# Query, key and value projections of the edge phase recast as split float32r products, with the split operands placed over the node-phase input buffer

A Trainium2 kernel in raw Bass, reviewed for correctness before it was run.

## The reference

~~~python
import numpy as np
import jax
import jax.numpy as jnp
def _softmax(x, axis=-1):
    return jax.nn.softmax(x, axis=axis)
def _gelu(x):
    return jax.nn.gelu(x, approximate=True)
def _silu(x):
    return jax.nn.silu(x)
def _sigmoid(x):
    return jax.nn.sigmoid(x)
def _layernorm(x, axis=-1, eps=1e-05):
    m = jnp.mean(x, axis=axis, keepdims=True)
    v = jnp.var(x, axis=axis, keepdims=True)
    return (x - m) / jnp.sqrt(v + eps)
def _scatter_add(tgt, idx, src, axis=0):
    return tgt.at[idx].add(src)
def _segment_sum(src, seg, n):
    return jax.ops.segment_sum(src, seg, n)
kernel_name = 'mk_gnn_resnorm_d2_gnn_r64_eb349b'
def setup_inputs(seed: int=0):
    np.random.seed(seed)
    _w = jnp.asarray
    def _rec_inputs():
        import jax
        import jax.numpy as jnp
        _gk = jax.random.key(seed)
        x = -0.0003713 + 1 * jax.random.normal(jax.random.fold_in(_gk, 1), (50000, 256), jnp.float32)
        src = jax.random.randint(jax.random.fold_in(_gk, 2), (12500,), 0, 50000, jnp.int32)
        dst = jnp.minimum((50000 * jax.random.uniform(jax.random.fold_in(_gk, 3), (12500,)) ** 2.0).astype(jnp.int32), 49999)
        _o = jnp.argsort(dst, stable=True)
        src = src[_o]
        dst = dst[_o]
        edge_attr_64 = -8.4373e-05 + 1.00001 * jax.random.normal(jax.random.fold_in(_gk, 12), (12500, 64), jnp.float32)
        edge_weight = jax.random.uniform(jax.random.fold_in(_gk, 14), (12500,), jnp.float32, 0.0, 0.999998)
        node_type_100 = jax.random.randint(jax.random.fold_in(_gk, 15), (50000,), 0, 100, jnp.int32)
        return (x, src, dst, edge_attr_64, edge_weight, node_type_100)
    x, src, dst, edge_attr_64, edge_weight, node_type_100 = _rec_inputs()
    def _L0_gnn_setup():
        import jax, jax.numpy as jnp
        import numpy as np
        N = 50000
        M = 12500
        H = 8
        DK = 32
        DV = 32
        DE = 256
        INV_SQRT_DK = float(1.0 / np.sqrt(DK))
        key = jax.random.key(seed)
        k0, k1, k2, k3 = jax.random.split(key, 4)
        x = jax.random.normal(k0, (N, DE), dtype=jnp.float32)
        edge_index = jax.random.randint(k1, (2, M), 0, N, dtype=jnp.int64)
        qkv_out = (2 * DK + DV) * H
        W_qkv = jax.random.normal(k2, (qkv_out, DE), dtype=jnp.float32) / np.sqrt(DE).astype(np.float32)
        b_qkv = jnp.zeros((qkv_out,), dtype=jnp.float32)
        W_ff = jax.random.normal(k3, (DE, DV * H), dtype=jnp.float32) / np.sqrt(DV * H).astype(np.float32)
        b_ff = jnp.zeros((DE,), dtype=jnp.float32)
        return {'x': x, 'edge_index': edge_index, 'W_qkv': W_qkv, 'b_qkv': b_qkv, 'W_ff': W_ff, 'b_ff': b_ff}
    _L0_gnn_all = _L0_gnn_setup()
    _L0_gnn_in = {k: v for k, v in _L0_gnn_all.items() if k in ('W_qkv', 'b_qkv', 'W_ff', 'b_ff')}
    del _L0_gnn_all
    def _L1_gnn_setup():
        import jax, jax.numpy as jnp
        import numpy as np
        N = 50000
        E = 12500
        C = 256
        RBF = 64
        NUM_SPECIES = 100
        CUTOFF = 5.0
        key = jax.random.key(seed)
        ks = jax.random.split(key, 10)
        node_z = jax.random.randint(ks[0], (N,), 0, NUM_SPECIES)
        node_feats = jax.random.normal(ks[1], (N, C), dtype=jnp.float32)
        senders = jax.random.randint(ks[2], (E,), 0, N)
        receivers = jnp.sort(jax.random.randint(ks[3], (E,), 0, N))
        edge_weight = jax.random.uniform(ks[4], (E,), dtype=jnp.float32)
        edge_feats = jax.random.normal(ks[5], (E, RBF), dtype=jnp.float32)
        embed_table = jax.random.normal(ks[6], (NUM_SPECIES, C), dtype=jnp.float32)
        lim_dp = float(np.sqrt(6.0 / (RBF + C)))
        W_dist = jax.random.uniform(ks[7], (RBF, C), minval=-lim_dp, maxval=lim_dp, dtype=jnp.float32)
        b_dist = jnp.zeros((C,), dtype=jnp.float32)
        lim_cb = float(np.sqrt(6.0 / (2 * C + C)))
        W_comb = jax.random.uniform(ks[8], (2 * C, C), minval=-lim_cb, maxval=lim_cb, dtype=jnp.float32)
        b_comb = jnp.zeros((C,), dtype=jnp.float32)
        return {'node_z': node_z, 'node_feats': node_feats, 'senders': senders, 'receivers': receivers, 'edge_weight': edge_weight, 'edge_feats': edge_feats, 'embed_table': embed_table, 'W_dist': W_dist, 'b_dist': b_dist, 'W_comb': W_comb, 'b_comb': b_comb}
    _L1_gnn_all = _L1_gnn_setup()
    _L1_gnn_in = {k: v for k, v in _L1_gnn_all.items() if k in ('embed_table', 'W_dist', 'b_dist', 'W_comb', 'b_comb')}
    del _L1_gnn_all
    return {'x': x, 'src': src, 'dst': dst, 'edge_attr_64': edge_attr_64, 'edge_weight': edge_weight, 'node_type_100': node_type_100, 'L0_gnn_W_qkv': _L0_gnn_in['W_qkv'], 'L0_gnn_b_qkv': _L0_gnn_in['b_qkv'], 'L0_gnn_W_ff': _L0_gnn_in['W_ff'], 'L0_gnn_b_ff': _L0_gnn_in['b_ff'], 'L1_gnn_embed_table': _L1_gnn_in['embed_table'], 'L1_gnn_W_dist': _L1_gnn_in['W_dist'], 'L1_gnn_b_dist': _L1_gnn_in['b_dist'], 'L1_gnn_W_comb': _L1_gnn_in['W_comb'], 'L1_gnn_b_comb': _L1_gnn_in['b_comb']}
def reference(x, src, dst, edge_attr_64, edge_weight, node_type_100, L0_gnn_W_qkv, L0_gnn_b_qkv, L0_gnn_W_ff, L0_gnn_b_ff, L1_gnn_embed_table, L1_gnn_W_dist, L1_gnn_b_dist, L1_gnn_W_comb, L1_gnn_b_comb):
    import jax
    import jax.numpy as jnp
    def _L0_gnn_ref(x, edge_index, W_qkv, b_qkv, W_ff, b_ff):
        import jax, jax.numpy as jnp
        import numpy as np
        N = 50000
        M = 12500
        H = 8
        DK = 32
        DV = 32
        DE = 256
        INV_SQRT_DK = float(1.0 / np.sqrt(DK))
        senders, receivers = (edge_index[0], edge_index[1])
        qkv = x @ W_qkv.T + b_qkv
        Q = qkv[:, :DK * H].reshape(N, H, DK)
        K = qkv[:, DK * H:2 * DK * H].reshape(N, H, DK)
        V = qkv[:, 2 * DK * H:].reshape(N, H, DV)
        att = jnp.einsum('mhd,mhd->mh', Q[receivers], K[senders]) * INV_SQRT_DK
        seg_max = jax.ops.segment_max(att, receivers, num_segments=N)
        e = jnp.exp(att - jax.lax.stop_gradient(seg_max)[receivers])
        denom = jax.ops.segment_sum(e, receivers, num_segments=N)[receivers]
        attention = jnp.where(denom > 0, e / denom, jnp.zeros_like(e))
        out = jax.ops.segment_sum(attention[:, :, None] * V[senders], receivers, num_segments=N)
        return out.reshape(N, H * DV) @ W_ff.T + b_ff
    def _L1_gnn_ref(node_z, node_feats, senders, receivers, edge_weight, edge_feats, embed_table, W_dist, b_dist, W_comb, b_comb):
        import jax, jax.numpy as jnp
        import numpy as np
        N = 50000
        E = 12500
        C = 256
        RBF = 64
        NUM_SPECIES = 100
        CUTOFF = 5.0
        cut = 0.5 * (jnp.cos(edge_weight * jnp.pi / CUTOFF) + 1.0)
        cut = cut * (edge_weight < CUTOFF).astype(jnp.float32)
        W = (edge_feats @ W_dist + b_dist) * cut[:, None]
        x_j = embed_table[node_z][senders]
        msgs = x_j * W
        agg = jax.ops.segment_sum(msgs, receivers, num_segments=node_feats.shape[0])
        out = jnp.concatenate([node_feats, agg], axis=1) @ W_comb + b_comb
        return out
    edge_index = jnp.stack([src, dst])
    x = _layernorm(x + _L0_gnn_ref(x, edge_index, L0_gnn_W_qkv, L0_gnn_b_qkv, L0_gnn_W_ff, L0_gnn_b_ff), axis=-1)
    x = _layernorm(x + _L1_gnn_ref(node_type_100, x, src, dst, edge_weight, edge_attr_64, L1_gnn_embed_table, L1_gnn_W_dist, L1_gnn_b_dist, L1_gnn_W_comb, L1_gnn_b_comb), axis=-1)
    return x
_drawn_inputs = setup_inputs
def setup_inputs(seed=0):
    import zlib
    import numpy as np
    out = dict(_drawn_inputs(seed))
    spreads = {'L0_gnn_b_qkv': (0.0, 0.296),
     'L0_gnn_b_ff': (0.0, 0.1),
     'L1_gnn_b_dist': (0.0, 0.324),
     'L1_gnn_b_comb': (0.0, 0.1)}
    factors = {'edge_weight': 8.0}
    for name, (base, spread) in spreads.items():
        noise = np.random.default_rng([zlib.crc32(name.encode()), seed]).standard_normal(out[name].shape)
        drawn = base * np.exp(spread * noise) if base else spread * noise
        out[name] = jnp.asarray(drawn.astype(out[name].dtype))
    for name, factor in factors.items():
        out[name] = (out[name] * factor).astype(out[name].dtype)
    return out
~~~

## The kernel before

This version passed the check below.

Parts that the change does not touch are left out, as marked.

~~~python
from contextlib import ExitStack
import concourse.bass as bass
from concourse import mybir
import numpy as np
P = 128
ALU = mybir.AluOpType
ACT = mybir.ActivationFunctionType
AX = mybir.AxisListType
F32 = mybir.dt.float32
BF16 = mybir.dt.bfloat16
I32 = mybir.dt.int32
EPS = 1e-5
FAR = 1.0e30
SKIP = float(1 << 20)
CUTOFF = 5.0
def after(eng, sem, count):
    if not (isinstance(count, int) and count < 1):
        eng.wait_ge(sem, count)
def back(h, par, k, unroll=2):
    return h + (par - k) // unroll, (par - k) % unroll
def build(nc, x, src, dst, attr, weight, ntype, w_qkv, b_qkv, w_ff, b_ff, table, w_dist, b_dist, w_comb, b_comb, out):
    N, D = x.shape
    E, RBF = attr.shape
    SPECIES = table.shape[0]
    DC = D // P
    HD = 32
    HPC = P // HD
    SCALE = float(1.0 / np.sqrt(HD))
    ROWS = 4
    STEP = P * ROWS
    SLOTS = 4
    G = -(-N // STEP)
    REST = N - (G - 1) * STEP
    REST_J = 3
    REST_P = REST // REST_J
    assert REST_P * REST_J == REST and REST_P % 16 == 0 and REST_P <= P and G % 2 == 0
    EB = 2 * P
    B = -(-E // EB)
    T = 2 * B
    FULL_T, REST_E = divmod(E, P)
    CHUNKS = 10
    CHUNK = E // CHUNKS
    assert CHUNK * CHUNKS == E
    assert T == FULL_T + 1 and B % 2 == 1 and T <= P
    ctx = ExitStack()
    def sb(name, shape, dt=F32):
        return ctx.enter_context(nc.sbuf_tensor(name, shape, dt))
    def sem(name):
        return ctx.enter_context(nc.semaphore(name))
    def sems(name):
        return [sem(f"{name}{i}") for i in range(2)]
    ps = ctx.enter_context(nc.psum_tensor("ps", [P, 8, 512], F32))
    def bank(k):
        return ps[:, k, :].rearrange("p (c n) -> p c n", c=2)
    ident = sb("ident", [P, P])
    ones_mean = sb("ones_mean", [P, P])
    head_sum = sb("head_sum", [P, P])
    lane = sb("lane", [P, 1])
    lane_i = sb("lane_i", [P, 1], I32)
    eps_col = sb("eps_col", [P, 1])
    one_col = sb("one_col", [P, 1])
    unsorted = sb("unsorted", [1, 1], I32)
    half_pi = sb("half_pi", [P, 1])
    neg_half = sb("neg_half", [P, ROWS])
    wc = sb("wc", [P, 2 * DC, D])
    wc_mean = sb("wc_mean", [P, 2 * DC])
    w_mix = sb("w_mix", [P, DC, D])
    bc = sb("bc", [P, D])
    bc_mean = sb("bc_mean", [P, 1])
    bff_row = sb("bff_row", [P, D])
    bff_col = sb("bff_col", [P, DC])
    bqkv = sb("bqkv", [P, 3 * DC])
    w_raw = sb("w_raw", [P, 3 * DC + DC, D])
    wT = sb("wT", [P, DC, 4 * D])
    wd = sb("wd", [RBF + 1, D])
    tab = sb("tab", [SPECIES, D])
    tab_res = sb("tab_res", [SPECIES, D])
    tab3 = sb("tab3", [SPECIES, 3, D], BF16)
    rows_i = sb("rows_i", [T, 3, P], I32)
    rows_f = sb("rows_f", [T, 4, P])
    cols = sb("cols", [P, 4, T])
    ct = sb("ct", [P, 4, T])
    ct_i = sb("ct_i", [P, T], I32)
    idx = sb("idx", [P, B, 6], I32)
    src_i = sb("src_i", [P, T], I32)
    cut = sb("cut", [P, B, 2])
    tyf = sb("tyf", [P, T])
    ty_rows = sb("ty_rows", [T, P])
    ty_idx = sb("ty_idx", [P, SLOTS, 1], I32)
    ty = sb("ty", [P, SLOTS, 1], I32)
    xin = sb("xin", [P, SLOTS, ROWS * D])
    zin = sb("zin", [P, 2, ROWS * D])
    zT = sb("zT", [P, 2, DC, ROWS * P])
    stat = sb("stat", [P, SLOTS, ROWS, 6])
    mv = sb("mv", [P, SLOTS, ROWS, 2])
    sd1 = sb("sd1", [P, SLOTS, ROWS])
    r1 = sb("r1", [P, SLOTS, ROWS])
    early = ExitStack()
    pairs_i, pairs_gt, descents = (early.enter_context(nc.sbuf_tensor(*a)) for a in (
        ("pairs_i", [T, 2, P], I32), ("pairs_gt", [T, P], F32), ("descents", [T, 1], F32)))
    dst_chunk, place, less, tied, early_tied = (early.enter_context(nc.sbuf_tensor(n, [P, CHUNK], dt)) for n, dt in (
        ("dst_chunk", I32), ("place", F32), ("less", F32), ("tied", F32), ("early_tied", F32)))
    s_dst, s_src, edge_i, rank_i = (early.enter_context(nc.sbuf_tensor(n, [P, T], I32)) for n in ("s_dst", "s_src", "edge_i", "rank_i"))
    s_wgt, dst_f, edge_f, rank = (early.enter_context(nc.sbuf_tensor(n, [P, T], F32)) for n in ("s_wgt", "dst_f", "edge_f", "rank"))
    part = early.enter_context(nc.sbuf_tensor("part", [P, 1], F32))
    m_rank, m_src, m_dst = (early.enter_context(nc.sbuf_tensor(n, [P, 1], I32)) for n in ("m_rank", "m_src", "m_dst"))
    m_wgt = early.enter_context(nc.sbuf_tensor("m_wgt", [P, 1], F32))
    m_attr = early.enter_context(nc.sbuf_tensor("m_attr", [P, RBF], F32))
    early.close()
    yn = sb("yn", [P, SLOTS, ROWS * D])
    junk = sb("junk", [P, ROWS, D])
    ss = sb("ss", [P, SLOTS, ROWS])
    sd2 = sb("sd2", [P, SLOTS, ROWS])
    r2 = sb("r2", [P, SLOTS, ROWS])
    on = sb("on", [P, SLOTS, ROWS * D])
    idx_b = sb("idx_b", [P, 3, 6], I32)
    cut_b = sb("cut_b", [P, 2, 2])
    xs = sb("xs", [P, 2, 2, D])
    xd = sb("xd", [P, 2, 2, D])
    at = sb("at", [P, 2, 2, RBF])
    atc = sb("atc", [P, 2, RBF + 1])
    dwin = sb("dwin", [P, 2, EB + 1], I32)
    tybc = sb("tybc", [P, 2, EB])
    same = sb("same", [P, 2, EB])
    neg = sb("neg", [P, 2, EB])
    hot = sb("hot", [P, EB], BF16)
    xsT = sb("xsT", [P, 2, EB])
    xdT = sb("xdT", [P, 2, 2, EB])
    qT = sb("qT", [P, 2, EB])
    vT = sb("vT", [P, 2, EB])
    prod = sb("prod", [P, 2, EB])
    atT = sb("atT", [RBF + 1, EB])
    emb = sb("emb", [P, 2, EB])
    msg = sb("msg", [P, 2, EB])
    mx = sb("mx", [P, 2, 2, EB + 1])
    dlt = sb("dlt", [P, 2, EB])
    raw = sb("raw", [P, 2, EB])
    ub = sb("ub", [P, 2, EB])
    resc = sb("resc", [P, 2, EB])
    ex = sb("ex", [P, 2, EB])
    ev = sb("ev", [P, 2, EB])
    den = sb("den", [P, 2, 2, EB])
    num = sb("num", [P, 2, 2, EB])
    agg = sb("agg", [P, 2, 2, EB])
    rd = sb("rd", [P, 2, 2, HPC])
    rdx = sb("rdx", [P, 2, 2, P])
    oT = sb("oT", [P, 2, EB])
    zeT = sb("zeT", [P, 2, EB])
    est = sb("est", [P, 2, 6])
# ... lines 150 to 163 left out
    s_wready = sem("mix_weights_ready")
    s_wtp = sem("weight_transposed")
    s_wtc = sem("weight_copied")
    s_ef = sem("edge_rows_float")
    s_ep = sem("edge_columns_transposed")
# ... lines 169 to 202 left out
    n_tf = sem("type_float")
    n_z = sem("node_z_ready")
    n_tp = sem("node_z_transposed")
    n_tc = sem("node_zT_copied")
    n_y = sem("node_product_ready")
# ... lines 208 to 220 left out
    s_w1 = sem("node_weights_landed")
    e_sci = sem("scatter_indices_copied")
    e_idx = sem("block_indices_copied")
    e_fc = sem("block_columns_copied")
    e_atc = sem("attributes_scaled")
    e_dw = sems("receivers_landed")
    e_tb = sems("types_landed")
    s_tyt = sem("types_transposed")
    s_tyc = sem("types_copied")
    s_tys = sem("types_stored")
    e_hot = sem("onehot_ready")
    e_same = sem("same_receiver_ready")
    e_neg = sem("restart_offset_ready")
    e_xsp = sem("source_rows_transposed")
    e_xdp = sem("receiver_rows_transposed")
    e_xsc = sem("source_rows_copied")
    e_xdc = sem("receiver_rows_copied")
    e_qp = sem("q_product")
    e_kp = sem("k_product")
    e_vp = sem("v_product")
    e_q = sem("q_ready")
    e_v = sem("v_ready")
    e_prod = sem("qk_ready")
    e_attp = sem("scores_ready")
    e_atp = sem("attributes_transposed")
    e_atT = sem("attributes_copied")
    e_embp = sem("embedding_product")
    e_emb = sem("embedding_copied")
    e_wdp = sem("filter_product")
    e_msg = sem("messages_ready")
    e_m0 = sem("maximum_carried")
    e_m = sem("running_maximum_ready")
    e_d = sem("score_minus_maximum")
    e_raw = sem("rescale_exponential")
    e_u = sem("maximum_drop")
# ... lines 256 to 265 left out
    e_o = sem("attention_ready")
    e_ffp = sem("ff_product")
    e_z = sem("edge_z_ready")
    e_zp = sem("edge_z_transposed")
# ... lines 270 to 279 left out
    src_o = nc.dram_tensor("src_o", [E], I32).ap()
    dst_o = nc.dram_tensor("dst_o", [E], I32).ap()
    weight_o = nc.dram_tensor("weight_o", [E], F32).ap()
    attr_o = nc.dram_tensor("attr_o", [E, RBF], F32).ap()
    type_rows = nc.dram_tensor("type_rows", [T * P], F32).ap()
    block = ctx.enter_context(nc.Block())
    x_steps = x[0:(G - 1) * STEP, :].rearrange("(g p j) d -> g p (j d)", p=P, j=ROWS)
    o_steps = out[0:(G - 1) * STEP, :].rearrange("(g p j) d -> g p (j d)", p=P, j=ROWS)
# ... lines 288 to 295 left out
    def node_steps(eng, node, first=0):
        for g in range(first, 2 * SLOTS):
            node(*divmod(g, SLOTS))
        H = (G - 3) // SLOTS
# ... lines 300 to 319 left out
    def _(sp):
# ... lines 321 to 353 left out
        def load(h, q):
            g = SLOTS * h + q
            sp.wait_ge(n_z, g - SLOTS + 1)
            own(sp, s_sp_passed)
            sp.wait_ge(n_tp, 2 * (g - SLOTS + 1))
            if size(g) == (P, ROWS):
                sp.dma_start(xin[:, q, :], x_steps[g]).then_inc(n_x[q], 16)
# ... lines 361 to 375 left out
        LAG = 6
        node_steps(sp, node, first=SLOTS)
        for g in range(G - LAG, G):
            store(*divmod(g, SLOTS))
        def row(a, lo, hi):
            return a[lo:hi].rearrange("(a n) -> a n", a=1)
        def edge_loads(h, par):
            b = 2 * h + par
# ... lines 384 to 419 left out
    def _(pool):
# ... lines 421 to 431 left out
        def move(t, e0):
# ... lines 433 to 440 left out
            for to, a in ((src_o.rearrange("(n a) -> n a", a=1), m_src), (dst_o.rearrange("(n a) -> n a", a=1), m_dst),
                          (weight_o.rearrange("(n a) -> n a", a=1), m_wgt), (attr_o, m_attr)):
                pool.indirect_dma_start(to, bass.IndirectOffsetOnAxis(m_rank[:], 0), a[:], None,
                                        bounds_check=E - 1, oob_is_err=False).then_inc(q_out, 16)
            pool.wait_ge(q_out, 64 * (t + 1))
        pool.wait_ge(o_flag, 1)
# ... lines 447 to 468 left out
        def z_add(h, q):
# ... lines 470 to 475 left out
            bb = bff_row[0:np_, :].rearrange("p (a d) -> p a d", a=1).to_broadcast([np_, nj, D])
            pool.tensor_tensor(z, xx, bb, ALU.add).then_inc(n_z, 1)
        def type_gather(h, q):
            g = SLOTS * h + q
# ... lines 480 to 522 left out
        def drop(h, par):
# ... lines 524 to 526 left out
            after(pool, e_raw, b)
            pool.tensor_tensor(ub[:], mx[:, par, :, 0:EB], mx[:, par, :, 1:EB + 1], ALU.subtract).then_inc(e_u, 1)
        def weigh(h, par):
            b = 2 * h + par
# ... lines 531 to 547 left out
        def scatter(h, par):
# ... lines 549 to 552 left out
            for t in range(2):
                pool.indirect_dma_start(out, bass.IndirectOffsetOnAxis(idx_b[:, 2, 2 * par + t:2 * par + t + 1], 0), oe[:, par, t, :], None,
                                        bounds_check=N - 1, oob_is_err=False).then_inc(e_sc[par], 16)
        def edge(h, par):
            b = 2 * h + par
# ... lines 558 to 577 left out
        L = B // 2
# ... lines 579 to 581 left out
    def _(pe):
        mm = pe.matmul
        pe.wait_ge(s_id, 1)
        pe.wait_ge(s_wchain, 7)
        for k in range(DC):
            last = mm(ps[:, 0, 0:D], ones_mean[:], wc[:, k, :], start=k == 0, stop=k == DC - 1)
        last.then_inc(s_cm, 1)
        pe.wait_ge(o_desc, 1)
        pe.wait_ge(s_hs, 10)
        mm(ps[0:1, 3, 0:1], descents[:], one_col[0:T, :], start=True, stop=True).then_inc(o_sum, 1)
        def x_transposes(h, q):
            g = SLOTS * h + q
            np_, nj = size(g)
            pe.wait_ge(n_x[q], 16 * (h + 1))
            for c in range(DC):
                after(pe, n_tc, 2 * (g - 1))
                for j in range(nj):
                    last = pe.transpose(ps[:, 2 * (q % 2) + c, j * P:j * P + np_],
                                        xin[0:np_, q, j * D + c * P:j * D + (c + 1) * P], ident[0:np_, 0:np_])
                last.then_inc(n_tp, 1)
        def z_product(h, q):
            g = SLOTS * h + q
# ... lines 604 to 606 left out
            for j in range(nj):
                for k in range(DC):
                    last = mm(ps[0:np_, 4 + 2 * (q % 2) + j // 2, (j % 2) * D:(j % 2 + 1) * D],
                              zT[:, q % 2, k, j * P:j * P + np_], w_mix[:, k, :], start=k == 0, stop=k == DC - 1)
                if j % 2 == 1 or j == nj - 1:
                    last.then_inc(n_y, 1)
        def node(h, q):
            hn, qn = back(h, q, -1, SLOTS)
            if inside(SLOTS * hn + qn):
                x_transposes(hn, qn)
            else:
                pe.wait_ge(n_tf, G)
                pe.wait_ge(n_tc, 2 * (G - 1))
                pe.transpose(ps[0:T, 2 * (G % 2), 0:P], tyf[:], ident[:]).then_inc(s_tyt, 1)
            z_product(h, q)
        pe.wait_ge(s_wready, 2)
        x_transposes(0, 0)
        pe.wait_ge(s_ef, 1)
        for k in range(4):
            last = pe.transpose(ps[:, 7, k * T:(k + 1) * T], rows_f[:, k, :], ident[0:T, 0:T])
        last.then_inc(s_ep, 1)
        pe.wait_ge(o_flag, 1)
        pe.wait_ge(s_ec, 1)
        node_steps(pe, node)
        def project(out_bank, weights, moving, done):
            for c in range(2):
                for k in range(DC):
                    last = mm(bank(out_bank)[:, c, :], wT[:, k, weights + c * P:weights + (c + 1) * P], moving[:, k, :],
                              start=k == 0, stop=k == DC - 1)
            last.then_inc(done, 1)
        def edge(h, par):
            b = 2 * h + par
            p1 = 1 - par
            now, one, two = within(b), within(b - 1), within(b - 2)
            if now:
                pe.wait_ge(e_g[par], 64 * (h + 1))
                after(pe, e_emb, b)
                for c in range(DC):
                    for t in range(2):
                        last = pe.transpose(bank(2)[:, c, t * P:(t + 1) * P], xd[:, par, t, c * P:(c + 1) * P], ident[:])
                last.then_inc(e_xdp, 1)
                after(pe, e_z, 2 * (b - 1))
                for c in range(DC):
                    for t in range(2):
                        last = pe.transpose(bank(1)[:, c, t * P:(t + 1) * P], xs[:, par, t, c * P:(c + 1) * P], ident[:])
                last.then_inc(e_xsp, 1)
            if two:
                pe.wait_ge(e_z, 2 * upto(b - 1))
                after(pe, e_atT, upto(b))
                for t in range(2):
                    for c in range(DC):
                        last = pe.transpose(bank(0)[:, t, c * P:(c + 1) * P], zeT[:, c, t * P:(t + 1) * P], ident[:])
                last.then_inc(e_zp, 1)
                pe.wait_ge(e_v, 2 * upto(b))
                for t in range(2):
                    for k in range(DC):
                        last = mm(bank(5)[:, t, :], zeT[:, k, t * P:(t + 1) * P], w_mix[:, k, :], start=k == 0, stop=k == DC - 1)
                last.then_inc(e_mixp, 1)
            if one:
                pe.wait_ge(e_den, 2 * upto(b))
                after(pe, e_o, b - 1)
                for t in range(2):
                    for c in range(DC):
                        o = (2 * t + c) * P
                        last = pe.transpose(ps[:, 7, o:o + P], den[:, p1, c, t * P:(t + 1) * P], ident[:])
                last.then_inc(e_denp, 1)
            if now:
                pe.wait_ge(e_xdc, b + 1)
                after(pe, e_t2, b - 1)
                project(3, 0, xdT[:, par], e_qp)
                pe.wait_ge(e_xsc, b + 1)
                after(pe, e_msg, b)
                project(4, D, xsT, e_kp)
            if one:
                pe.wait_ge(e_rdx, upto(b))
                for c in range(DC):
                    for t in range(2):
                        last = pe.transpose(bank(7)[:, c, t * P:(t + 1) * P], rdx[:, t, c, :], ident[:])
                last.then_inc(e_rdp, 1)
            if now:
                after(pe, e_y, 2 * (b - 1))
                project(5, 2 * D, xsT, e_vp)
                pe.wait_ge(e_atc, 3 * (b + 1))
                after(pe, e_st, b - 1)
                for t in range(2):
                    last = pe.transpose(ps[0:RBF + 1, 0, t * P:(t + 1) * P], atc[:, t, :], ident[:])
                last.then_inc(e_atp, 1)
                pe.wait_ge(e_hot, b + 1)
                for c in range(2):
                    for s in range(3):
                        last = mm(bank(2)[:, c, :], tab3[:, s, c * P:(c + 1) * P], hot[0:SPECIES, :], start=s == 0, stop=s == 2)
                last.then_inc(e_embp, 1)
                pe.wait_ge(e_prod, 2 * (b + 1))
                after(pe, e_d, b)
                for c in range(2):
                    last = mm(bank(6)[:, c, :], head_sum[:], prod[:, c, :], start=True, stop=True)
                last.then_inc(e_attp, 1)
            if one:
                pe.wait_ge(e_o, upto(b))
                project(1, 3 * D, oT, e_ffp)
                pe.wait_ge(e_agg, 2 * upto(b))
                pe.wait_ge(e_q, 2 * upto(b + 1))
                for t in range(2):
                    for k in range(DC):
                        last = mm(bank(3)[:, t, :], agg[:, p1, k, t * P:(t + 1) * P], wc[:, 2 + k, :], start=k == 0, stop=k == DC - 1)
                last.then_inc(e_aggp, 1)
            if now:
                pe.wait_ge(e_atT, b + 1)
                for c in range(2):
                    last = mm(bank(4)[:, c, :], wd[:, c * P:(c + 1) * P], atT[:], start=True, stop=True)
                last.then_inc(e_wdp, 1)
        pe.wait_ge(n_yy, 2 * G)
        pe.wait_ge(s_w, 16 * 6)
        for k in range(DC):
            for r in range(4 * DC):
                pe.transpose(ps[:, 4 + 2 * k + r // 4, (r % 4) * P:(r % 4 + 1) * P],
                             w_raw[:, r, k * P:(k + 1) * P], ident[:]).then_inc(s_wtp, 1)
        pe.wait_ge(s_tyc, 1)
        pe.wait_ge(s_wtc, 4)
        edge_turns(pe, edge)
    @block.scalar
    def _(act):
        def zT_copy(h, q):
            g = SLOTS * h + q
            for c in range(DC):
                act.wait_ge(n_tp, 2 * g + c + 1)
                after(act, n_y, 2 * (g - 1))
                act.activation(zT[:, q % 2, c, :], ps[:, 2 * (q % 2) + c, :], ACT.Identity, bias=bff_col[:, c:c + 1]).then_inc(n_tc, 1)
        def std1(h, q):
            g = SLOTS * h + q
            np_, nj = size(g)
            act.wait_ge(n_mv, g + 1)
            after(act, n_r1, g - SLOTS + 1)
            act.activation(sd1[0:np_, q, 0:nj], mv[0:np_, q, 0:nj, 1], ACT.Sqrt, bias=eps_col[0:np_, :]).then_inc(n_s1, 1)
        def squares(h, q):
            g = SLOTS * h + q
# ... lines 743 to 753 left out
        def final(h, q):
# ... lines 755 to 758 left out
            for j in range(2):
                last = act.activation(on[0:np_, q, j * D:(j + 1) * D], yn[0:np_, q, j * D:(j + 1) * D], ACT.Copy,
                                      scale=r2[0:np_, q, j:j + 1])
            last.then_inc(n_oa, 1)
        def node(h, q):
# ... lines 764 to 769 left out
            if not inside(g + 1):
                act.wait_ge(s_tyt, 1)
                act.activation(ty_rows[:], ps[0:T, 2 * (G % 2), 0:P], ACT.Copy).then_inc(s_tyc, 1)
            squares(h, q)
        act.wait_ge(s_w1, 16 * 4)
        zT_copy(0, 0)
        act.wait_ge(s_echain, 7)
        act.activation(ct[:, 3, :], ct[:, 2, :], ACT.Sin, bias=half_pi[:], scale=-float(np.pi) / CUTOFF).then_inc(s_sin, 1)
        std1(0, 0)
        node_steps(act, node)
        final(*divmod(G - 1, SLOTS))
        def edge(h, par):
            b = 2 * h + par
            p2 = par
            h3, p3 = back(h, par, 3)
            last = isinstance(b, int) and b == B - 1
            if within(b):
                act.wait_ge(e_xdp, b + 1)
                after(act, e_z, 2 * (b - 1))
                act.activation(xdT[:, par].rearrange("p c n -> p (c n)"), ps[:, 2, :], ACT.Copy).then_inc(e_xdc, 1)
                act.wait_ge(e_xsp, b + 1)
                after(act, e_vp, b)
                act.activation(xsT[:].rearrange("p c n -> p (c n)"), ps[:, 1, :], ACT.Copy).then_inc(e_xsc, 1)
                act.wait_ge(e_at[par], 16 * (h + (2 if last else 1)))
                act.wait_ge(e_fc, b + 1)
                after(act, e_atp, b)
                for t in range(2):
                    act.activation(atc[:, t, 0:RBF], at[:, par, t, :], ACT.Copy, scale=cut_b[:, par, t:t + 1]).then_inc(e_atc, 1)
                act.activation(atc[:, :, RBF], cut_b[:, par, 0:2], ACT.Copy).then_inc(e_atc, 1)
            if within(b - 1):
                act.wait_ge(e_rd, upto(b))
                after(act, e_rdp, upto(b - 1))
                act.activation(rdx[:].rearrange("p t c (h a) -> p (t c h) a", a=HD),
                               rd[:].rearrange("p t c (h a) -> p (t c h) a", a=1).to_broadcast([P, 4 * HPC, HD]), ACT.Copy).then_inc(e_rdx, 1)
            if within(b - 3):
                act.wait_ge(e_r, b - 1)
                after(act, e_sc[p3], 32 * h3)
                for t in range(2):
                    act.activation(oe[:, p3, t, :], ye[:, p3, t, :], ACT.Copy, scale=er[:, 2 + t:3 + t]).then_inc(e_oe, 1)
            if within(b - 2):
                act.wait_ge(e_y, 2 * upto(b - 1))
# ... lines 811 to 814 left out
            if within(b):
                act.wait_ge(e_qp, b + 1)
                after(act, e_prod, 2 * b)
                for c in range(2):
                    act.activation(qT[:, c, :], bank(3)[:, c, :], ACT.Identity, bias=bqkv[:, c:c + 1]).then_inc(e_q, 1)
                act.wait_ge(e_vp, b + 1)
                after(act, e_ev, b)
                for c in range(2):
                    act.activation(vT[:, c, :], bank(5)[:, c, :], ACT.Identity, bias=bqkv[:, 4 + c:5 + c]).then_inc(e_v, 1)
                act.wait_ge(e_atp, b + 1)
                after(act, e_wdp, b)
                act.activation(atT[:], ps[0:RBF + 1, 0, 0:EB], ACT.Copy).then_inc(e_atT, 1)
                act.wait_ge(e_embp, b + 1)
                after(act, e_msg, b)
                act.activation(emb[:].rearrange("p c n -> p (c n)"), ps[:, 2, :], ACT.Copy).then_inc(e_emb, 1)
                act.wait_ge(e_d, b + 1)
                after(act, e_ev, b)
                act.activation(ex[:], dlt[:], ACT.Exp, scale=SCALE).then_inc(e_ex, 1)
                act.wait_ge(e_u, b + 1)
                after(act, e_resc, b)
                act.activation(raw[:], ub[:], ACT.Exp, scale=SCALE).then_inc(e_raw, 1)
        for k in range(DC):
            for r in range(2):
                act.wait_ge(s_wtp, 8 * k + 4 * r + 4)
                act.activation(wT[:, k, r * 512:(r + 1) * 512], ps[:, 4 + 2 * k + r, :], ACT.Copy).then_inc(s_wtc, 1)
        edge_turns(act, edge)
    @block.vector
    def _(dve):
        dve.memset(head_sum[:], 0.0).then_inc(s_hs, 1)
        dve.memset(half_pi[:], float(np.pi) / 2).then_inc(s_hs, 1)
        for a in (mx, den, num, agg):
            dve.memset(a[:, 1], 0.0).then_inc(s_hs, 1)
        dve.memset(dwin[:, 0, 0:1], -5).then_inc(s_hs, 1)
        dve.memset(eps_col[:], EPS).then_inc(s_hs, 1)
        dve.memset(one_col[:], 1.0).then_inc(s_hs, 1)
        dve.memset(mom[:], 1.0).then_inc(s_hs, 1)
        dve.wait_ge(s_hs, 10)
        for q in range(HPC):
            dve.memset(head_sum[q * HD:(q + 1) * HD, q * HD:(q + 1) * HD], 1.0).then_inc(s_hs, 1)
        dve.wait_ge(s_w1, 16 * 4)
        dve.wait_ge(s_id, 1)
        for c in range(DC):
# ... lines 857 to 864 left out
        for c in range(2 * DC):
            dve.tensor_scalar(wc[:, c, :], wc[:, c, :], wc_mean[:, c:c + 1], None, ALU.subtract).then_inc(s_wchain, 1)
        dve.tensor_scalar(bc[:], bc[:], bc_mean[:], None, ALU.subtract).then_inc(s_wchain, 1)
        dve.wait_ge(o_rows, 16 * 4)
        dve.tensor_tensor(pairs_gt[:], pairs_i[:, 0, :], pairs_i[:, 1, :], ALU.is_gt).then_inc(o_gt, 1)
# ... lines 870 to 872 left out
        for c in range(DC):
            dve.tensor_tensor(w_mix[:, c, :], wc[:, c, :], ps[:, 0, 0:D], ALU.subtract).then_inc(s_wready, 1)
        dve.wait_ge(o_sum, 1)
        dve.tensor_copy(unsorted[:], ps[0:1, 3, 0:1]).then_inc(o_flag, 1)
        dve.wait_ge(o_flag, 1)
        def compare(c, t):
# ... lines 879 to 916 left out
        dve.wait_ge(s_ep, 1)
        dve.tensor_copy(cols[:].rearrange("p k t -> p (k t)"), ps[:, 7, 0:4 * T]).then_inc(s_ec, 1)
        dve.wait_ge(s_ec, 1)
        dve.scalar_tensor_tensor(out=ct[:, 0, :], in0=cols[:, 3, :], scalar=-1.0, in1=cols[:, 3, :], op0=ALU.mult, op1=ALU.max).then_inc(s_echain, 1)
# ... lines 921 to 946 left out
        def stats(h, q):
            g = SLOTS * h + q
            np_, nj = size(g)
            dve.wait_ge(n_z, g + 1)
            after(dve, n_mv, g - SLOTS + 1)
            for j in range(nj):
# ... lines 953 to 969 left out
        def y(h, q):
# ... lines 971 to 976 left out
            for j in range(nj):
                if j % 2 == 0:
                    dve.wait_ge(n_y, 2 * g + j // 2 + 1)
                last = dve.scalar_tensor_tensor(out=yn[0:np_, q, j * D:(j + 1) * D],
                                                in0=ps[0:np_, 4 + 2 * (q % 2) + j // 2, (j % 2) * D:(j % 2 + 1) * D],
                                                scalar=r1[0:np_, q, j:j + 1], in1=bc[0:np_, :], op0=ALU.mult, op1=ALU.add)
                if j % 2 == 1 or j == nj - 1:
# ... lines 984 to 1006 left out
            if inside(g + 2):
                stats(*back(h, q, -2, SLOTS))
            if inside(g + 1):
                rstd1(*back(h, q, -1, SLOTS))
            if inside(g + 2):
                moments(*back(h, q, -2, SLOTS))
            rstd2(h, q)
        for q in range(2):
            stats(0, q)
            moments(0, q)
        rstd1(0, 0)
        node_steps(dve, node)
        final(*divmod(G - 1, SLOTS))
        def edge(h, par):
            b = 2 * h + par
            p1, p2 = 1 - par, par
            now, one, two = within(b), within(b - 1), within(b - 2)
            if two:
                dve.wait_ge(e_zp, upto(b - 1))
                after(dve, e_mv, 2 * upto(b - 2))
                for t in range(2):
                    last = dve.bn_stats(est[:, t, :], bank(0)[:, t, :])
                last.then_inc(e_st, 1)
                dve.wait_ge(e_st, upto(b - 1))
                after(dve, e_ra, b - 2)
                own(dve, s_dve_passed)
                for t in range(2):
                    dve.bn_aggr(mom[:, t, :], est[:, t, :]).then_inc(e_mv, 1)
            if two:
                dve.wait_ge(e_aggp, upto(b - 1))
                after(dve, e_y, 2 * upto(b - 2))
                dve.tensor_tensor(t2[:], bank(3), bc[:].rearrange("p (a d) -> p a d", a=1).to_broadcast([P, 2, D]), ALU.add).then_inc(e_t2, 1)
            if one:
                dve.wait_ge(e_wdp, upto(b))
                dve.wait_ge(e_emb, upto(b))
                after(dve, e_agg, 2 * upto(b - 1))
                dve.tensor_tensor(msg[:], bank(4), emb[:], ALU.mult).then_inc(e_msg, 1)
                dve.wait_ge(e_msg, upto(b))
                after(dve, e_aggp, upto(b - 2))
# ... lines 1046 to 1048 left out
            if one:
                dve.wait_ge(e_denp, upto(b))
                after(dve, e_rdx, upto(b - 1))
                dve.reciprocal(rd[:].rearrange("p t c h -> p (t c h)"), ps[:, 7, :].rearrange("p (a f) -> p a f", f=HD)[:, :, 0]).then_inc(e_rd, 1)
            if two:
                dve.wait_ge(e_mixp, upto(b - 1))
# ... lines 1055 to 1057 left out
                for t in range(2):
                    dve.scalar_tensor_tensor(out=ye[:, p2, t, :], in0=bank(5)[:, t, :], scalar=er[:, t:t + 1], in1=t2[:, t, :],
                                             op0=ALU.mult, op1=ALU.add).then_inc(e_y, 1)
            if now:
                dve.wait_ge(e_tb[par], 16 * (h + 1))
                after(dve, e_embp, b)
# ... lines 1064 to 1067 left out
                dve.tensor_scalar(neg[:, par, :], same[:, par, :], -1.0, FAR, ALU.add, ALU.mult).then_inc(e_neg, 1)
                dve.wait_ge(e_kp, b + 1)
                after(dve, e_attp, b)
                for c in range(2):
                    dve.wait_ge(e_q, 2 * b + c + 1)
                    dve.scalar_tensor_tensor(out=prod[:, c, :], in0=bank(4)[:, c, :], scalar=bqkv[:, 2 + c:3 + c], in1=qT[:, c, :],
                                             op0=ALU.add, op1=ALU.mult).then_inc(e_prod, 1)
            if one:
                dve.wait_ge(e_rdp, upto(b))
                dve.wait_ge(e_num, 2 * upto(b))
                after(dve, e_ffp, upto(b - 1))
                dve.tensor_tensor(oT[:], bank(7), num[:, p1], ALU.mult).then_inc(e_o, 1)
            if now:
                after(dve, e_m, 2 * b)
                after(dve, e_u, b - 1)
# ... lines 1083 to 1086 left out
                for c in range(2):
                    dve.tensor_tensor_scan(out=mx[:, par, c, 1:EB + 1], data0=neg[:, par, :], data1=bank(6)[:, c, :],
                                           initial=mx[:, par, c, 0:1], op0=ALU.add, op1=ALU.max).then_inc(e_m, 1)
                dve.wait_ge(e_m, 2 * (b + 1))
                after(dve, e_ex, b)
                dve.tensor_tensor(dlt[:], bank(6), mx[:, par, :, 1:EB + 1], ALU.subtract).then_inc(e_d, 1)
            if one:
                dve.wait_ge(e_ffp, upto(b))
                after(dve, e_mixp, upto(b - 1))
                for c in range(2):
                    dve.scalar_tensor_tensor(out=zeT[:, c, :], in0=bank(1)[:, c, :], scalar=bff_col[:, c:c + 1], in1=xdT[:, p1, c, :],
                                             op0=ALU.add, op1=ALU.add).then_inc(e_z, 1)
            if now:
                dve.wait_ge(e_raw, b + 1)
                after(dve, e_num, 2 * b)
                dve.scalar_tensor_tensor(out=resc[:], in0=raw[:], scalar=1.0,
                                         in1=same[:, par, :].rearrange("p (a n) -> p a n", a=1).to_broadcast([P, 2, EB]),
                                         op0=ALU.min, op1=ALU.mult).then_inc(e_resc, 1)
                dve.wait_ge(e_resc, b + 1)
                dve.wait_ge(e_ex, b + 1)
                after(dve, e_denp, b - 1)
                after(dve, e_den, 2 * b)
                for c in range(2):
                    dve.tensor_tensor_scan(out=den[:, par, c, :], data0=resc[:, c, :], data1=ex[:, c, :],
                                           initial=den[:, 1 - par, c, EB - 1:EB], op0=ALU.mult, op1=ALU.add).then_inc(e_den, 1)
                dve.wait_ge(e_ev, b + 1)
                after(dve, e_num, 2 * b)
                for c in range(2):
                    dve.tensor_tensor_scan(out=num[:, par, c, :], data0=resc[:, c, :], data1=ev[:, c, :],
                                           initial=num[:, 1 - par, c, EB - 1:EB], op0=ALU.mult, op1=ALU.add).then_inc(e_num, 1)
        dve.wait_ge(s_w, 16 * 6)
        dve.tensor_copy(tab3[:, 0, :], tab[:]).then_inc(s_tab, 1)
        dve.wait_ge(s_tab, 1)
        dve.tensor_tensor(tab_res[:], tab[:], tab3[:, 0, :], ALU.subtract).then_inc(s_tab, 1)
        dve.wait_ge(s_tab, 2)
        dve.tensor_copy(tab3[:, 1, :], tab_res[:]).then_inc(s_tab, 1)
        dve.wait_ge(s_tab, 3)
        dve.tensor_tensor(tab[:], tab_res[:], tab3[:, 1, :], ALU.subtract).then_inc(s_tab, 1)
        dve.wait_ge(s_tab, 4)
        dve.tensor_copy(tab3[:, 2, :], tab[:]).then_inc(s_tab, 1)
        dve.wait_ge(s_tab, 5)
        edge_turns(dve, edge)
    ctx.close()
_INS = ["x", "src", "dst", "edge_attr_64", "edge_weight", "node_type_100", "L0_gnn_W_qkv", "L0_gnn_b_qkv", "L0_gnn_W_ff",
        "L0_gnn_b_ff", "L1_gnn_embed_table", "L1_gnn_W_dist", "L1_gnn_b_dist", "L1_gnn_W_comb", "L1_gnn_b_comb"]
def kernel(**inputs):
    import numpy as _np
    import concourse.bacc as _bacc
    from concourse import mybir as _mybir
    from concourse.bass_utils import run_bass_kernel_spmd as _run
    nc = _bacc.Bacc("TRN2", target_bir_lowering=False, num_devices=1)
    arrays, args = {}, []
    for name in _INS:
        a = _np.ascontiguousarray(inputs[name])
        arrays[f"in_{name}_dram"] = a
        args.append(nc.dram_tensor(f"in_{name}_dram", a.shape, _mybir.dt.from_np(a.dtype), kind="ExternalInput").ap())
    out = nc.dram_tensor("out_dram", inputs["x"].shape, _mybir.dt.float32, kind="ExternalOutput").ap()
# ... lines 1144 to 1147 left out
~~~

## The change

The edge phase's three fp32 projections become sums of three float32r matmuls each: high by high, high by low and low by high. ScalarE writes the rounded high parts of the weights and of the transposed node rows, and VectorE subtracts them from the originals to get the low parts. The feed-forward weight stays fp32 in its own `wff`. To save SBUF, the split weights and two of the activation parts occupy the space of `xin`, which the node phase no longer needs by then.

~~~diff
--- before.py
+++ after.py
@@ -8,8 +8,9 @@
 AX = mybir.AxisListType
 F32 = mybir.dt.float32
 BF16 = mybir.dt.bfloat16
 I32 = mybir.dt.int32
+F32R = mybir.dt.float32r
 EPS = 1e-5
 FAR = 1.0e30
 SKIP = float(1 << 20)
 CUTOFF = 5.0
@@ -70,9 +71,9 @@
     bff_row = sb("bff_row", [P, D])
     bff_col = sb("bff_col", [P, DC])
     bqkv = sb("bqkv", [P, 3 * DC])
     w_raw = sb("w_raw", [P, 3 * DC + DC, D])
-    wT = sb("wT", [P, DC, 4 * D])
+    wff = sb("wff", [P, DC, D])
     wd = sb("wd", [RBF + 1, D])
     tab = sb("tab", [SPECIES, D])
     tab_res = sb("tab_res", [SPECIES, D])
     tab3 = sb("tab3", [SPECIES, 3, D], BF16)
@@ -87,8 +88,12 @@
     tyf = sb("tyf", [P, T])
     ty_rows = sb("ty_rows", [T, P])
     ty_idx = sb("ty_idx", [P, SLOTS, 1], I32)
     ty = sb("ty", [P, SLOTS, 1], I32)
+    late = ExitStack()
+    w_hi, w_lo = (late.enter_context(nc.sbuf_tensor(n, [P, DC, 3 * D], F32R)) for n in ("w_hi", "w_lo"))
+    xs_lo, xd_hi = (late.enter_context(nc.sbuf_tensor(n, [P, 2, EB], F32R)) for n in ("xs_lo", "xd_hi"))
+    late.close()
     xin = sb("xin", [P, SLOTS, ROWS * D])
     zin = sb("zin", [P, 2, ROWS * D])
     zT = sb("zT", [P, 2, DC, ROWS * P])
     stat = sb("stat", [P, SLOTS, ROWS, 6])
@@ -123,9 +128,10 @@
     tybc = sb("tybc", [P, 2, EB])
     same = sb("same", [P, 2, EB])
     neg = sb("neg", [P, 2, EB])
     hot = sb("hot", [P, EB], BF16)
-    xsT = sb("xsT", [P, 2, EB])
+    xs_hi = sb("xs_hi", [P, 2, EB], F32R)
+    xd_lo = sb("xd_lo", [P, 2, EB], F32R)
     xdT = sb("xdT", [P, 2, 2, EB])
     qT = sb("qT", [P, 2, EB])
     vT = sb("vT", [P, 2, EB])
     prod = sb("prod", [P, 2, EB])
@@ -234,8 +240,12 @@
     e_xsp = sem("source_rows_transposed")
     e_xdp = sem("receiver_rows_transposed")
     e_xsc = sem("source_rows_copied")
     e_xdc = sem("receiver_rows_copied")
+    e_xdh = sem("receiver_high_parts")
+    e_xdl = sem("receiver_low_parts")
+    e_xsl = sem("source_low_parts")
+    s_wlo = sem("weight_low_parts")
     e_qp = sem("q_product")
     e_kp = sem("k_product")
     e_vp = sem("v_product")
     e_q = sem("q_ready")
@@ -627,13 +637,15 @@
         last.then_inc(s_ep, 1)
         pe.wait_ge(o_flag, 1)
         pe.wait_ge(s_ec, 1)
         node_steps(pe, node)
-        def project(out_bank, weights, moving, done):
+        def project(out_bank, weights, hi, lo, done):
             for c in range(2):
+                o = weights + c * P
                 for k in range(DC):
-                    last = mm(bank(out_bank)[:, c, :], wT[:, k, weights + c * P:weights + (c + 1) * P], moving[:, k, :],
-                              start=k == 0, stop=k == DC - 1)
+                    mm(bank(out_bank)[:, c, :], w_hi[:, k, o:o + P], hi[:, k, :], start=k == 0, stop=False)
+                    mm(bank(out_bank)[:, c, :], w_hi[:, k, o:o + P], lo[:, k, :], start=False, stop=False)
+                    last = mm(bank(out_bank)[:, c, :], w_lo[:, k, o:o + P], hi[:, k, :], start=False, stop=k == DC - 1)
             last.then_inc(done, 1)
         def edge(h, par):
             b = 2 * h + par
             p1 = 1 - par
@@ -672,21 +684,24 @@
                 last.then_inc(e_denp, 1)
             if now:
                 pe.wait_ge(e_xdc, b + 1)
                 after(pe, e_t2, b - 1)
-                project(3, 0, xdT[:, par], e_qp)
+                pe.wait_ge(e_xdh, b + 1)
+                pe.wait_ge(e_xdl, b + 1)
+                project(3, 0, xd_hi, xd_lo, e_qp)
                 pe.wait_ge(e_xsc, b + 1)
+                pe.wait_ge(e_xsl, b + 1)
                 after(pe, e_msg, b)
-                project(4, D, xsT, e_kp)
+                project(4, D, xs_hi, xs_lo, e_kp)
             if one:
                 pe.wait_ge(e_rdx, upto(b))
                 for c in range(DC):
                     for t in range(2):
                         last = pe.transpose(bank(7)[:, c, t * P:(t + 1) * P], rdx[:, t, c, :], ident[:])
                 last.then_inc(e_rdp, 1)
             if now:
                 after(pe, e_y, 2 * (b - 1))
-                project(5, 2 * D, xsT, e_vp)
+                project(5, 2 * D, xs_hi, xs_lo, e_vp)
                 pe.wait_ge(e_atc, 3 * (b + 1))
                 after(pe, e_st, b - 1)
                 for t in range(2):
                     last = pe.transpose(ps[0:RBF + 1, 0, t * P:(t + 1) * P], atc[:, t, :], ident[:])
@@ -702,9 +717,12 @@
                     last = mm(bank(6)[:, c, :], head_sum[:], prod[:, c, :], start=True, stop=True)
                 last.then_inc(e_attp, 1)
             if one:
                 pe.wait_ge(e_o, upto(b))
-                project(1, 3 * D, oT, e_ffp)
+                for c in range(2):
+                    for k in range(DC):
+                        last = mm(bank(1)[:, c, :], wff[:, k, c * P:(c + 1) * P], oT[:, k, :], start=k == 0, stop=k == DC - 1)
+                last.then_inc(e_ffp, 1)
                 pe.wait_ge(e_agg, 2 * upto(b))
                 pe.wait_ge(e_q, 2 * upto(b + 1))
                 for t in range(2):
                     for k in range(DC):
@@ -721,9 +739,10 @@
             for r in range(4 * DC):
                 pe.transpose(ps[:, 4 + 2 * k + r // 4, (r % 4) * P:(r % 4 + 1) * P],
                              w_raw[:, r, k * P:(k + 1) * P], ident[:]).then_inc(s_wtp, 1)
         pe.wait_ge(s_tyc, 1)
-        pe.wait_ge(s_wtc, 4)
+        pe.wait_ge(s_wtc, 6)
+        pe.wait_ge(s_wlo, 4)
         edge_turns(pe, edge)
     @block.scalar
     def _(act):
         def zT_copy(h, q):
@@ -786,11 +805,13 @@
             if within(b):
                 act.wait_ge(e_xdp, b + 1)
                 after(act, e_z, 2 * (b - 1))
                 act.activation(xdT[:, par].rearrange("p c n -> p (c n)"), ps[:, 2, :], ACT.Copy).then_inc(e_xdc, 1)
+                after(act, e_qp, b)
+                act.activation(xd_hi[:].rearrange("p c n -> p (c n)"), ps[:, 2, :], ACT.Copy).then_inc(e_xdh, 1)
                 act.wait_ge(e_xsp, b + 1)
                 after(act, e_vp, b)
-                act.activation(xsT[:].rearrange("p c n -> p (c n)"), ps[:, 1, :], ACT.Copy).then_inc(e_xsc, 1)
+                act.activation(xs_hi[:].rearrange("p c n -> p (c n)"), ps[:, 1, :], ACT.Copy).then_inc(e_xsc, 1)
                 act.wait_ge(e_at[par], 16 * (h + (2 if last else 1)))
                 act.wait_ge(e_fc, b + 1)
                 after(act, e_atp, b)
                 for t in range(2):
@@ -832,12 +853,16 @@
                 act.activation(ex[:], dlt[:], ACT.Exp, scale=SCALE).then_inc(e_ex, 1)
                 act.wait_ge(e_u, b + 1)
                 after(act, e_resc, b)
                 act.activation(raw[:], ub[:], ACT.Exp, scale=SCALE).then_inc(e_raw, 1)
+        act.wait_ge(n_tp, 2 * G)
+        act.wait_ge(n_z, G)
         for k in range(DC):
-            for r in range(2):
-                act.wait_ge(s_wtp, 8 * k + 4 * r + 4)
-                act.activation(wT[:, k, r * 512:(r + 1) * 512], ps[:, 4 + 2 * k + r, :], ACT.Copy).then_inc(s_wtc, 1)
+            act.wait_ge(s_wtp, 8 * k + 4)
+            act.activation(w_hi[:, k, 0:2 * D], ps[:, 4 + 2 * k, :], ACT.Copy).then_inc(s_wtc, 1)
+            act.wait_ge(s_wtp, 8 * k + 8)
+            act.activation(w_hi[:, k, 2 * D:3 * D], ps[:, 5 + 2 * k, 0:D], ACT.Copy).then_inc(s_wtc, 1)
+            act.activation(wff[:, k, :], ps[:, 5 + 2 * k, D:2 * D], ACT.Copy).then_inc(s_wtc, 1)
         edge_turns(act, edge)
     @block.vector
     def _(dve):
         dve.memset(head_sum[:], 0.0).then_inc(s_hs, 1)
@@ -1020,8 +1045,16 @@
         def edge(h, par):
             b = 2 * h + par
             p1, p2 = 1 - par, par
             now, one, two = within(b), within(b - 1), within(b - 2)
+            if now:
+                dve.wait_ge(e_xdc, b + 1)
+                dve.wait_ge(e_xdh, b + 1)
+                after(dve, e_qp, b)
+                dve.tensor_tensor(xd_lo[:], xdT[:, par], xd_hi[:], ALU.subtract).then_inc(e_xdl, 1)
+                dve.wait_ge(e_xsc, b + 1)
+                after(dve, e_vp, b)
+                dve.tensor_tensor(xs_lo[:], bank(1), xs_hi[:], ALU.subtract).then_inc(e_xsl, 1)
             if two:
                 dve.wait_ge(e_zp, upto(b - 1))
                 after(dve, e_mv, 2 * upto(b - 2))
                 for t in range(2):
@@ -1113,8 +1146,14 @@
                 after(dve, e_num, 2 * b)
                 for c in range(2):
                     dve.tensor_tensor_scan(out=num[:, par, c, :], data0=resc[:, c, :], data1=ev[:, c, :],
                                            initial=num[:, 1 - par, c, EB - 1:EB], op0=ALU.mult, op1=ALU.add).then_inc(e_num, 1)
+        dve.wait_ge(n_tp, 2 * G)
+        dve.wait_ge(n_z, G)
+        for k in range(DC):
+            dve.wait_ge(s_wtc, 3 * (k + 1))
+            dve.tensor_tensor(w_lo[:, k, 0:2 * D], ps[:, 4 + 2 * k, :], w_hi[:, k, 0:2 * D], ALU.subtract).then_inc(s_wlo, 1)
+            dve.tensor_tensor(w_lo[:, k, 2 * D:3 * D], ps[:, 5 + 2 * k, 0:D], w_hi[:, k, 2 * D:3 * D], ALU.subtract).then_inc(s_wlo, 1)
         dve.wait_ge(s_w, 16 * 6)
         dve.tensor_copy(tab3[:, 0, :], tab[:]).then_inc(s_tab, 1)
         dve.wait_ge(s_tab, 1)
         dve.tensor_tensor(tab_res[:], tab[:], tab3[:, 0, :], ALU.subtract).then_inc(s_tab, 1)
~~~

## The check

The check is the build for the chip, then a run in the instruction-level simulator with its race detector on. The run must end, and the outputs must be finite and agree with the reference within bounds. The ways it can end:

A. it passes
B. a data race: two accesses to the same memory (SBUF, PSUM or DRAM) that nothing orders, a PSUM bank conflict among them
C. a semaphore race: a wait that different increments can meet, or an increment or clear that is not ordered with a wait and can change what the wait sees
D. deadlock or hang: instructions wait on each other for ever, whether the build finds the cycle, the simulator stops, or the run times out
E. NaN or inf turns up in an output or on the way
F. wrong values: finite, but they differ from the reference by more than the check allows
G. a read of memory that was never written or still holds another tile's data, or an access out of bounds
H. the build refuses the kernel: no space, an operand or instruction that the hardware rules do not allow, or a check of the builder such as low-precision accumulation
I. the chip stops the program with an error

## The review, before the run

**Space taken from `xin` (highest risk).** `w_hi` and `w_lo` take 2·768·4 = 6144 B each per partition. `xs_lo` and `xd_hi` take 2048 B each. The sum is 16384 B, and `xin` is 4·1024·4 = 16384 B, so `late` covers `xin` and does not reach `zin`.
- The visible readers of `xin` are the PE transposes (`n_tp`, two per step) and Pool's `z_add` (`n_z`, one per step).
- ScalarE and VectorE each run `wait_ge(n_tp, 2 * G)` and `wait_ge(n_z, G)` before their first write there. Both totals are reached exactly: PE does step 0 ahead and step g+1 inside each `node`.
- The load DMAs are ordered through PE's wait on `n_x`.
- Overall SBUF use falls: `wT` gave 8192 B, while `wff` and `xd_lo` take 4096 B.

**Weight preparation.** For each k, PE fills banks 4+2k and 5+2k, with one `s_wtp` per transpose.
- ScalarE waits for 8k+4 and then 8k+8, and makes three copies per k, so `s_wtc` ends at 6.
- VectorE waits for 3(k+1) and reads the same banks only after ScalarE has left them. While it reads banks 4 and 5, ScalarE can only be on 6 and 7.
- `s_wlo` ends at 4. PE waits for 6 and 4 before `edge_turns`.
- Columns 512:768 lie in the first half of bank 5+2k and the FF weights in the second, as the slices say. All of `w_hi`, `w_lo` and `wff` is written.

**`xd_hi` and `xd_lo`, single buffers.** ScalarE rewrites `xd_hi` after `e_qp` ≥ b. That PE product had waited for `e_xdl`, so VectorE's read of the old `xd_hi` is ordered too. `xd_lo` is rewritten after `e_qp` ≥ b. VectorE reads `xdT[:, par]` after `e_xdc`. The overwrite two blocks later waits for `e_z`, which follows that block's FF product and hence its `e_xdl`.

**`xs_hi` and `xs_lo`.** Both are rewritten after `e_vp` ≥ b, the last PE reader. VectorE's read of `xs_hi` is covered by PE's `wait_ge(e_xsl, b + 1)` before K.

**Banks 1 and 2.** VectorE reads bank 1 only after `e_xsc`, so ScalarE is finished with it. PE next writes bank 1 with the FF product (after block 0, with the source transposes of the next turn), after its wait on `e_xsl`. ScalarE's second read of bank 2 is covered by `wait_ge(e_xdh, b + 1)`, ahead of the embedding product.

**Deadlock.** VectorE now starts block b waiting for ScalarE's copies of block b.
- Those need PE's transposes, `e_z` at 2(b-1), `e_qp` at b and `e_vp` at b, all from turn b-1 or from the head of PE's turn b.
- ScalarE's turn b-1 ends with `e_raw`, which VectorE's turn b-1 already awaited.
- For b ≥ 2 VectorE's first wait was already `e_zp`, behind the same PE transposes, so no new dependence on the gathers arises.
- At b = 0 and 1 the visible code gives the gather no dependence on the displaced VectorE work.
- PE's wait for `e_t2` ≥ b-1 is met: VectorE computes both low parts and then `t2` before it needs `e_kp`.

**Semaphores.** Each new one has a single incrementing engine, and `e_xdh`, `e_xdl` and `e_xsl` have one increment per block, against waits of b+1.

**Matmul groups.** Each group has six matmuls, with `start` only on the first and `stop` only on the last. The `start` of half c=1 clears written-bits after half c=0 is complete, as before; the Trainium skill's PSUM page says bits are cleared, not data.

**Dtypes and numerics.** Both matmul operands are always float32r. Every writer of those tensors is a ScalarE copy or VectorE subtract with float32r output. M is 128, N is 256 and outputs start at partition 0. Each VectorE subtract has at most one PSUM input. Only the low-by-low term is dropped, a second-order error. Mixed-dtype subtraction already existed for `tab_res`.

**Least trust.** The builder's rules for float32r operands, and the unseen Pool code that reads `xin` and orders the gathers.

A 0.86, B 0.04, C 0.01, D 0.02, E 0.01, F 0.02, G 0.01, H 0.03, I 0.00

Forecast: A.

## The result

The version passed the check.

## Why

The run ended with outputs inside the bounds and no race reported, so the change holds as checked. What follows explains this from the code.

**Overlay.** `late` holds 6144 + 6144 + 2048 + 2048 = 16384 B per partition, the size of `xin` (4·1024·4 B). ScalarE and VectorE both pass `wait_ge(n_tp, 2 * G)` and `wait_ge(n_z, G)` before their first write there. `n_tp` rises by two and `n_z` by one per step, so both totals mean that the last step's reads of `xin` are done. One further tensor in `late` would have reached into `zin`, whose readers these waits do not name.

**Low parts.** In block 0, PE's `pe.wait_ge(e_xsl, b + 1)` is what orders VectorE's write of `xs_lo` before the K and V products. The preceding `e_xdl` wait comes too early, because VectorE writes `xd_lo` first. Without the `e_xsl` line, PE could in block 0 read `xs_lo` while it is being written, or find old `xin` bytes there. From block 1 on, PE's `after(pe, e_msg, b)` ahead of the K product also waits for VectorE's turn b, in which `msg` is issued after both subtracts.

**Rewriting the single buffers.** In turn b-1 ScalarE already waits for `e_qp` ≥ b and `e_vp` ≥ b before its `qT` and `vT` copies. The new `after(act, e_qp, b)` therefore repeats an order that ScalarE already had. PE's products in turn b-1 waited for `e_xdl` and `e_xsl`, so VectorE's reads of the high parts are behind them as well.

**Place in VectorE's turn.** The subtracts stand at the head, ahead of `dve.wait_ge(e_kp, b + 1)`. In PE's code `pe.wait_ge(e_xsl, b + 1)` stands before the K product that raises `e_kp`. Had the subtract of `xs_lo` come after VectorE's `e_kp` wait, each engine would have waited for the other. At the head, VectorE waits for ScalarE's copies and for the Q and V products of turn b-1. The copies wait for PE's transposes of this turn, for the same products, and for `e_z` at 2(b-1), which VectorE raised by the end of its turn b-1.

**PSUM banks.** `xsT` is gone, so VectorE takes the exact source rows from bank 1. It does so after `e_xsc`, when ScalarE has left the bank. In weight preparation VectorE waits for `3 * (k + 1)`, which includes the `wff` copy from bank 5+2k. With a wait for only two of the three copies, VectorE's read of columns 0:256 could overlap ScalarE's read of columns 256:512. The Trainium skill's PSUM page says that two engines on one bank and quadrant collide even at disjoint columns.

**Accumulation.** Halves c=0 and c=1 share a bank. All six matmuls of c=0 are issued before the `start` of c=1. With c as the inner loop, the second `start` would have cleared the first half's written-bits, and later terms would have replaced its sum.

**Not settled.** No run leaves a part out, so it is not shown which waits are necessary; several are implied by others. The error margin is not shown. Nor is it shown how the simulator rounds float32r, or whether a single float32r product would also have passed (not run). The left-out Pool and SP lines rest on the pass alone.

## On a chip

The pass does not show what precision a float32r write or matmul keeps on a chip, and the split into high and low parts depends on it; nothing shown states this. The Trainium skill's PSUM page says that float32r matmuls force the full column group and that silicon clears by the quadrants written; with all 128 output partitions written, the two come to the same here. Speed on a chip was not run.

## The review in hindsight

The forecast of A was right. The deciding steps were the byte count, "The sum is 16384 B, and `xin` is 4·1024·4 = 16384 B", together with the two totals 2·G and G, and the turn-by-turn deadlock walk, which placed both subtracts ahead of VectorE's wait for `e_kp`.

The bank reasoning was sound as well: it followed bank 1 from ScalarE to VectorE to PE, and saw that the third `s_wtc` increment covers the `wff` copy.

Two points were thinner. The review rightly placed the rewrite of `xd_hi` after `e_qp` ≥ b, but did not say that ScalarE's own wait for `e_qp` in the turn before already gives that order. It also called the dropped term "a second-order error" without a size and without asking how float32r rounds. Neither changes the forecast, and the shown material gives no rounding rule to work the second one out.

## What to carry to other kernels

When operands are split into high and low parts, follow each low part to its reader and find a wait that covers it, in the first block as well as in later ones; a wait on another part written earlier by the same engine is not enough. Place the producing instruction before any wait in its own engine that depends on the product. When a dead buffer's space is used again, add up the bytes of both sides and match the totals waited for to every reader and writer of the old tensor. When a second engine starts to read a PSUM bank, check that its read is ordered against every access of the first one to that bank in the same quadrants, those at other columns included.
